# A change to a kernel

A Trainium2 kernel in Tile for eight cores. Each change is traced through the code before it is run; then its result is given, and at the end why.

## The inputs

From the reference program:

~~~python
kernel_name = 'mk_sandwich_d1_jaxref_r8_d74506'
~~~

The reference program's inputs, by name, type and shape, before any split over the cores:

~~~text
L0_attn_x: bfloat16 [16, 256, 128]
L0_attn_w_qkv: bfloat16 [384, 128]
L0_attn_b_qkv: bfloat16 [384]
L0_attn_w_o: bfloat16 [128, 128]
L0_attn_b_o: bfloat16 [128]
L0_ffn_Wqkv: bfloat16 [384, 128]
L0_ffn_bqkv: bfloat16 [384]
L0_ffn_Wo: bfloat16 [128, 128]
L0_ffn_bo: bfloat16 [128]
L0_ffn_g1: bfloat16 [128]
L0_ffn_be1: bfloat16 [128]
L0_ffn_g2: bfloat16 [128]
L0_ffn_be2: bfloat16 [128]
L0_ffn_Wg: bfloat16 [8, 128]
L0_ffn_W1: bfloat16 [8, 128, 512]
L0_ffn_b1: bfloat16 [8, 512]
L0_ffn_W2: bfloat16 [8, 512, 128]
L0_ffn_b2: bfloat16 [8, 128]
~~~

## The kernel

This version passes the check below.

~~~python
import ml_dtypes
import numpy as np
import concourse.bass as bass
import concourse.tile as tile
from concourse import mybir
from concourse.kernels.custom_comms.mesh import tile_mesh_allgather_device, tile_mesh_alltoall_device
F32 = mybir.dt.float32
BF16 = mybir.dt.bfloat16
F16 = mybir.dt.float16
ALU = mybir.AluOpType
AF = mybir.ActivationFunctionType
AX = mybir.AxisListType
EPS = 1e-5
GROUPS = [list(range(8))]
CAP = 64
def input_shard_spec():
    return {"L0_attn_x": (("core_a", "core_b", "hbm"), None, None)}
def _consts():
    p = np.arange(128)
    eye = np.eye(128)
    pos = p % 8
    bf = np.zeros((128, 7, 128), np.float32)
    bf[:, 0] = eye
    bf[:, 1] = eye - 1.0 / 128
    bf[:, 2] = p[:, None] < p[None, :]
    bf[:, 3] = 1.0
    for r in range(8):
        bf[r, 4] = pos == r
        bf[r, 5] = -30000.0 * (pos != r)
    blk = np.zeros((128, 8, 64), np.float32)
    for r in range(8):
        blk[r, r] = 1.0
    bf = np.concatenate([bf.reshape(128, -1), blk.reshape(128, -1)], 1)
    f32 = np.zeros((128, 128 + 4 + 4 + 16 + 16), np.float32)
    f32[:, 0:128] = eye - 1.0 / 128
    for k in range(4):
        f32[:, 128 + k] = (p % 32) // 8 == k
        f32[:, 132 + k] = p + 128 * k
    f32[:, 136:152] = np.tile(float(CAP) * np.arange(8), 2)[None, :]
    f32[:, 152:168] = np.tile(8.0 - np.arange(8), 2)[None, :]
    h = np.zeros((128, 512 + 256), np.float16)
    h[:, :512] = np.arange(512)[None, :]
    h[:, 512:640] = eye
    h[:, 640:768] = 1.0
    return bf.astype(ml_dtypes.bfloat16), f32, h
def kernel(tc: tile.TileContext, ins: dict, outs: list) -> None:
    nc = tc.nc
    out = outs[0]
    x = ins["L0_attn_x"]
    cb_np, cf_np, ch_np = _consts()
    cb_d = nc.inline_tensor(cb_np, name="cb")
    cf_d = nc.inline_tensor(cf_np, name="cf")
    ch_d = nc.inline_tensor(ch_np, name="ch")
    V, A, G, T = nc.vector, nc.scalar, nc.gpsimd, nc.tensor
    with (
        tc.tile_pool(name="const", bufs=1) as cp,
        tc.tile_pool(name="work", bufs=1) as wk,
        tc.tile_pool(name="rot", bufs=3) as rot,
        tc.tile_pool(name="psb", bufs=2, space=bass.MemoryType.PSUM) as psb,
        tc.tile_pool(name="psa", bufs=4, space=bass.MemoryType.PSUM) as psa,
    ):
        def acc(dt=F32, n=512):
            return psa.tile([128, n], dt, name="acc", tag="acc")
        def wt(shape, dt, name):
            return wk.tile(shape, dt, name=name)
        x0 = wt([128, 4, 128], BF16, "x0")
        for S in range(8):
            (nc.sync if S % 2 == 0 else nc.scalar).dma_start(
                out=x0[16 * S : 16 * S + 16, :, :].rearrange("p b d -> p (b d)"),
                in_=x[:, 32 * S : 32 * S + 32, :].rearrange("s (a b) d -> s a (b d)", b=4),
            )
        cb = cp.tile([128, cb_np.shape[1]], BF16, name="cb")
        G.dma_start(out=cb[:], in_=cb_d[:, :])
        ident, cen, tri, ones_b, mskl, mskr = (cb[:, 128 * k : 128 * k + 128] for k in range(6))
        blk = cb[:, 896 : 896 + 512]
        wq1 = cp.tile([128, 3, 128], BF16, name="wq1")
        G.dma_start(out=wq1[:], in_=ins["L0_attn_w_qkv"][:, :].rearrange("(t p) d -> p t d", p=128))
        brow = cp.tile([12, 128], BF16, name="brow")
        G.dma_start(out=brow[0:3, :], in_=ins["L0_attn_b_qkv"][:].rearrange("(t p) -> t p", p=128))
        cf = cp.tile([128, cf_np.shape[1]], F32, name="cf")
        G.dma_start(out=cf[:], in_=cf_d[:, :])
        wo1 = cp.tile([128, 128], BF16, name="wo1")
        nc.sync.dma_start(out=wo1[:], in_=ins["L0_attn_w_o"][:, :])
        G.dma_start(out=brow[3:6, :], in_=ins["L0_ffn_bqkv"][:].rearrange("(t p) -> t p", p=128))
        for k, nm in enumerate(("L0_attn_b_o", "L0_ffn_bo", "L0_ffn_g1", "L0_ffn_be1")):
            nc.sync.dma_start(out=brow[6 + k : 7 + k, :], in_=ins[nm][:].unsqueeze(0))
        wq2 = cp.tile([128, 3, 128], BF16, name="wq2")
        nc.sync.dma_start(out=wq2[:], in_=ins["L0_ffn_Wqkv"][:, :].rearrange("(t p) d -> p t d", p=128))
        wo2 = cp.tile([128, 128], BF16, name="wo2")
        nc.sync.dma_start(out=wo2[:], in_=ins["L0_ffn_Wo"][:, :])
        wg = cp.tile([8, 128], BF16, name="wg")
        nc.sync.dma_start(out=wg[:], in_=ins["L0_ffn_Wg"][:, :])
        gb = cp.tile([128, 4, 128], BF16, name="gb")
        for k, nm in enumerate(("L0_ffn_g1", "L0_ffn_be1", "L0_ffn_g2", "L0_ffn_be2")):
            nc.sync.dma_start(out=gb[:, k, :], in_=ins[nm][:].partition_broadcast(128))
        ch = cp.tile([128, ch_np.shape[1]], F16, name="ch")
        nc.sync.dma_start(out=ch[:], in_=ch_d[:, :])
        iota, ident16, ones16 = ch[:, 0:512], ch[:, 512:640], ch[:, 640:768]
        b1p = cp.tile([128, 4, 128], BF16, name="b1p")
        G.memset(b1p[:], 0.0)
        nc.sync.dma_start(out=b1p[0:8, :, :], in_=ins["L0_ffn_b1"][:, :].rearrange("(k e) (c f) -> (e c) k f", e=2, c=4))
        b2b = cp.tile([128, 4, 128], BF16, name="b2b")
        b2v = ins["L0_ffn_b2"][:, :].rearrange("(k e) d -> e k d", e=2)
        for e in range(2):
            nc.sync.dma_start(out=b2b[64 * e : 64 * e + 64, :, :], in_=b2v[e].partition_broadcast(64))
        w1 = cp.tile([128, 8, 512], BF16, name="w1")
        nc.sync.dma_start(out=w1[:], in_=ins["L0_ffn_W1"][:, :, :].rearrange("e d f -> d e f"))
        w2 = cp.tile([128, 32, 128], BF16, name="w2")
        nc.sync.dma_start(out=w2[:], in_=ins["L0_ffn_W2"][:, :, :].rearrange("e (c p) d -> p (e c) d", p=128))
        epsc = cp.tile([128, 1], F32, name="epsc")
        V.memset(epsc[:], EPS)
        def stats(src, n, name):
            st = wt([128, n, 6], F32, name + "_st")
            mv = wt([128, n, 2], F32, name + "_mv")
            ln = wt([128, n], F32, name + "_ln")
            rs = wt([128, n], F32, name + "_rs")
            for b in range(n):
                V.bn_stats(out=st[:, b, :], in_=src[:, b, :])
            for b in range(n):
                V.bn_aggr(out=mv[:, b, :], in_=st[:, b, :])
            A.activation(out=ln[:], in_=mv[:, :, 1], func=AF.Ln, bias=epsc[:])
            A.activation(out=rs[:], in_=ln[:], func=AF.Exp, scale=-0.5)
            return mv, rs
        def norm(eng, dst, src, mv, rs, b):
            eng.tensor_scalar(
                out=dst, in0=src, scalar1=mv[:, b, 0:1], scalar2=rs[:, b : b + 1], op0=ALU.subtract, op1=ALU.mult
            )
        a32 = wt([128, 4, 128], F32, "a32")
        a16 = wt([128, 4, 128], BF16, "a16")
        alo = wt([128, 4, 128], BF16, "alo")
        mv, rs = stats(x0, 4, "ln0")
        for b in range(4):
            norm(V, a16[:, b, :], x0[:, b, :], mv, rs, b)
        pt = acc(BF16, 1024)
        for b in range(4):
            T.transpose(pt[:, 128 * b : 128 * b + 128], a16[:, b, :], ident)
        aT = wt([128, 2, 4, 64], BF16, "aT")
        for s in range(2):
            (V.tensor_copy if s == 0 else A.copy)(
                out=aT[:, s].rearrange("p b (S a) -> p b S a", a=8),
                in_=pt[:, 0:512].rearrange("p (b S s a) -> p s b S a", b=4, S=8, s=2)[:, s],
            )
        aT = aT[:].rearrange("p s b t -> p (s b t)")
        def transpose_w(w, name):
            pt = acc(BF16, 1024)
            for t in range(3):
                T.transpose(pt[:, 128 * t : 128 * t + 128], w[:, t, :], ident)
            o = cp.tile([128, 3, 128], BF16, name=name)
            V.tensor_copy(out=o[:].rearrange("p t e -> p (t e)"), in_=pt[:, 0:384])
            return o
        wq1T = transpose_w(wq1, "wq1T")
        pb = acc(BF16, 1024)
        T.transpose(pb[:, 0:3], brow[0:3, :], ident[0:3, 0:3])
        bc1 = cp.tile([128, 3], F32, name="bc1")
        V.tensor_copy(out=bc1[:], in_=pb[:, 0:3])
        kT = wt([128, 512], BF16, "kT")
        qb = wt([128, 512], BF16, "qb")
        q4 = wt([128, 4, 512], BF16, "q4")
        vA = wt([128, 4, 16, 9], BF16, "vA")
        G.memset(vA[:, :, :, 8:9], 1.0)
        for s in range(2):
            cs = slice(256 * s, 256 * s + 256)
            pq = acc()
            T.matmul(pq[:, 0:256], lhsT=wq1T[:, 0, :], rhs=aT[:, cs], start=True, stop=True)
            pk = acc()
            T.matmul(pk[:, 0:256], lhsT=wq1T[:, 1, :], rhs=aT[:, cs], start=True, stop=True)
            V.tensor_scalar(out=qb[:, cs], in0=pq[:, 0:256], scalar1=bc1[:, 0:1], scalar2=None, op0=ALU.add)
            A.activation(out=kT[:, cs], in_=pk[:, 0:256], func=AF.Identity, bias=bc1[:, 1:2])
            for k in range(4):
                V.tensor_scalar(out=q4[:, k, cs], in0=qb[:, cs], scalar1=cf[:, 128 + k : 129 + k], scalar2=None, op0=ALU.mult)
            pv = acc()
            for m in range(2):
                t = 2 * s + m
                T.matmul(pv[:, 128 * m : 128 * m + 128], lhsT=aT[:, 128 * t : 128 * t + 128], rhs=wq1T[:, 2, :], start=True, stop=True)
            V.tensor_copy(out=vA[:, 2 * s : 2 * s + 2, :, 0:8], in_=pv[:, 0:256].rearrange("p (t h c) -> p t h c", t=2, h=16))
        pb = acc(BF16, 1024)
        T.transpose(pb[:, 0:12], brow[:], ident[0:12, 0:12])
        bc = cp.tile([128, 12], F32, name="bc")
        V.tensor_copy(out=bc[:, 0:10], in_=pb[:, 0:10])
        bcb = cp.tile([128, 12], BF16, name="bcb")
        V.tensor_copy(out=bcb[:, 0:10], in_=pb[:, 0:10])
        pw = acc()
        T.matmul(pw[:, 0:128], lhsT=wo1[:], rhs=cen, start=True, stop=True)
        wo1T = cp.tile([128, 128], BF16, name="wo1T")
        V.tensor_copy(out=wo1T[:], in_=pw[:, 0:128])
        bo1p = cp.tile([128, 128], BF16, name="bo1p")
        G.memset(bo1p[:], 0.0)
        pw = acc()
        T.matmul(pw[0:1, 0:128], lhsT=bcb[:, 2:3], rhs=wo1T[:], start=True, stop=False)
        T.matmul(pw[0:1, 0:128], lhsT=bcb[:, 6:7], rhs=cen, start=False, stop=True)
        V.tensor_copy(out=bo1p[0:1, :], in_=pw[0:1, 0:128])
        for b in range(4):
            norm(G, a32[:, b, :], x0[:, b, :], mv, rs, b)
            G.tensor_tensor(out=alo[:, b, :], in0=a32[:, b, :], in1=a16[:, b, :], op=ALU.subtract)
        SC1 = float(1.0 / np.sqrt(np.float32(128)))
        SC2 = float(1.0 / np.sqrt(32.0))
        def attention1(g):
            hT = wt([128, 2, 128], BF16, "hT%d" % g)
            pr = psa.tile([128, 512], F32, name="pr", tag="acc")
            prv = pr[:, 0:256].rearrange("p (b d) -> p b d", b=2)
            for s in range(2):
                po = acc()
                pov = po[:, 0:144].rearrange("p (h c) -> p h c", h=16)
                for ip in range(2):
                    ex = []
                    for m in range(2):
                        sc = psb.tile([128, 1024], F32, name="sc", tag="big")
                        for i2 in range(2):
                            i = 2 * ip + i2
                            T.matmul(
                                sc[:, 512 * i2 : 512 * i2 + 512].rearrange("p (j l) -> p j l", j=4),
                                lhsT=kT[32 * i : 32 * i + 32, 256 * s + 128 * m : 256 * s + 128 * m + 128],
                                rhs=q4[32 * i : 32 * i + 32, :, 256 * s + 128 * g : 256 * s + 128 * g + 128],
                                start=True, stop=True, tile_position=(32 * i, 0),
                            )
                        e = rot.tile([128, 8, 128], BF16, name="ex", tag="ex%d" % m)
                        A.activation(out=e[:].rearrange("p j l -> p (j l)"), in_=sc[:], func=AF.Exp, scale=SC1)
                        ex.append(e)
                    for ij in range(8):
                        for m in range(2):
                            T.matmul(
                                pov[:, 8 * ip + ij, :], lhsT=ex[m][:, ij, :], rhs=vA[:, 2 * s + m, 8 * ip + ij, :],
                                start=(m == 0), stop=(m == 1),
                            )
                rc = wt([128, 16], F32, "rc%d%d" % (g, s))
                V.reciprocal(out=rc[:], in_=pov[:, :, 8])
                hd = rot.tile([128, 128], BF16, name="hd", tag="hd")
                V.tensor_tensor(
                    out=hd[:].rearrange("p (h c) -> p h c", h=16), in0=pov[:, :, 0:8],
                    in1=rc[:].unsqueeze(2).to_broadcast([128, 16, 8]), op=ALU.mult,
                )
                pt = acc(BF16, 1024)
                T.transpose(pt[:, 0:128], hd[:], ident)
                V.tensor_copy(
                    out=hT[:].rearrange("p b (S s a) -> p s b S a", S=8, s=2)[:, s],
                    in_=pt[:, 0:128].rearrange("p (b S a) -> p b S a", b=2, S=8),
                )
            for b in range(2):
                T.matmul(prv[:, b, :], lhsT=ident, rhs=a16[:, 2 * g + b, :], start=True, stop=False)
                T.matmul(prv[:, b, :], lhsT=ident, rhs=alo[:, 2 * g + b, :], start=False, stop=False)
                T.matmul(prv[:, b, :], lhsT=ones_b, rhs=bo1p[:], start=False, stop=False)
                T.matmul(prv[:, b, :], lhsT=hT[:, b, :], rhs=wo1T[:], start=False, stop=True)
            mv, rs = stats(prv, 2, "ln1%d" % g)
            x1s = wt([128, 2, 128], F32, "x1s%d" % g)
            for b in range(2):
                V.scalar_tensor_tensor(
                    out=x1s[:, b, :], in0=prv[:, b, :], scalar=rs[:, b : b + 1], in1=x0[:, 2 * g + b, :], op0=ALU.mult, op1=ALU.add
                )
            return x1s
        def exchange(g, x1s):
            x1 = wt([128, 2, 128], F32, "x1%d" % g)
            tile_mesh_alltoall_device(
                tc, x1[:].rearrange("p b d -> p (b d)"), x1s[:].rearrange("p b d -> p (b d)"),
                pattern="R (S p) f -> S (R p) f", sizes={"S": 8, "R": 8, "p": 16}, replica_groups=GROUPS,
            )
            return x1
        x1s0 = attention1(0)
        x1_0 = exchange(0, x1s0)
        wq2T = transpose_w(wq2, "wq2T")
        pb = acc(BF16, 1024)
        T.transpose(pb[:, 0:128], wo2[:], ident)
        T.transpose(pb[:, 128:136], wg[:], ident[0:8, 0:8])
        wo2T = cp.tile([128, 128], BF16, name="wo2T")
        V.tensor_copy(out=wo2T[:], in_=pb[:, 0:128])
        wgT = cp.tile([128, 8], BF16, name="wgT")
        V.tensor_copy(out=wgT[:], in_=pb[:, 128:136])
        bo2p = cp.tile([128, 128], BF16, name="bo2p")
        G.memset(bo2p[:], 0.0)
        pw = acc()
        T.matmul(pw[0:1, 0:128], lhsT=bcb[:, 5:6], rhs=wo2T[:], start=True, stop=False)
        T.matmul(pw[0:1, 0:128], lhsT=bcb[:, 7:8], rhs=ident, start=False, stop=True)
        V.tensor_copy(out=bo2p[0:1, :], in_=pw[0:1, 0:128])
        wgp = cp.tile([128, 8], F32, name="wgp")
        V.tensor_scalar(out=wgp[:], in0=wgT[:], scalar1=bc[:, 8:9], scalar2=None, op0=ALU.mult)
        pw = acc()
        T.matmul(pw[:, 0:8], lhsT=cf[:, 0:128], rhs=wgp[:], start=True, stop=True)
        def split(src, name):
            hi = cp.tile([128, 8], BF16, name=name + "h")
            lo = cp.tile([128, 8], BF16, name=name + "l")
            V.tensor_copy(out=hi[:], in_=src)
            V.tensor_tensor(out=lo[:], in0=src, in1=hi[:], op=ALU.subtract)
            return hi, lo
        gch, gcl = split(pw[:, 0:8], "gc")
        pw = acc()
        T.matmul(pw[:, 0:8], lhsT=wo2[:], rhs=gch[:], start=True, stop=False)
        T.matmul(pw[:, 0:8], lhsT=wo2[:], rhs=gcl[:], start=False, stop=True)
        goh, gol = split(pw[:, 0:8], "go")
        colb = cp.tile([128, 2, 128], BF16, name="colb")
        pw = acc()
        T.matmul(pw[:, 0:1], lhsT=wo2T[:], rhs=bcb[:, 5:6], start=True, stop=True)
        bo2c = cp.tile([128, 1], F32, name="bo2c")
        V.tensor_tensor(out=bo2c[:], in0=pw[:, 0:1], in1=bc[:, 7:8], op=ALU.add)
        V.tensor_copy(out=colb[:, 0, :], in_=bo2c[:].to_broadcast([128, 128]))
        V.tensor_copy(out=colb[:, 1, :], in_=bc[:, 9:10].to_broadcast([128, 128]))
        pw = acc()
        T.matmul(pw[:, 0:8], lhsT=colb[:, 1, :], rhs=wgT[:], start=True, stop=True)
        lc = cp.tile([128, 2, 8], F32, name="lc")
        V.tensor_copy(out=lc[:], in_=pw[:, 0:8].unsqueeze(1).to_broadcast([128, 2, 8]))
        g1b, be1b, g2b, be2b = (gb[:, k, :] for k in range(4))
        q2s, v2s = [], []
        for g in range(2):
            q2 = wt([128, 4, 256], BF16, "q2%d" % g)
            G.memset(q2[:], 0.0)
            v2 = wt([128, 2, 4, 33], BF16, "v2%d" % g)
            G.memset(v2[:, :, :, 32:33], 1.0)
            q2s.append(q2)
            v2s.append(v2)
        def layer2(g, x1):
            N = lambda nm: "%s%d" % (nm, g)
            ev = V.tensor_copy if g == 0 else A.copy
            mv, rs = stats(x1, 2, N("ln2"))
            c16 = wt([128, 2, 128], BF16, N("c16"))
            c32 = wt([128, 2, 128], F32, N("c32"))
            clo = wt([128, 2, 128], BF16, N("clo"))
            for b in range(2):
                norm(V, c16[:, b, :], x1[:, b, :], mv, rs, b)
            for b in range(2):
                norm(G, c32[:, b, :], x1[:, b, :], mv, rs, b)
                G.tensor_tensor(out=clo[:, b, :], in0=c32[:, b, :], in1=c16[:, b, :], op=ALU.subtract)
            pt = acc(BF16, 1024)
            for b in range(2):
                T.transpose(pt[:, 128 * b : 128 * b + 128], c16[:, b, :], ident)
            cT = wt([128, 256], BF16, N("cT"))
            ev(out=cT[:], in_=pt[:, 0:256])
            pq = acc()
            T.matmul(pq[:, 0:256], lhsT=wq2T[:, 0, :], rhs=cT[:], start=True, stop=True)
            pk = acc()
            T.matmul(pk[:, 0:256], lhsT=wq2T[:, 1, :], rhs=cT[:], start=True, stop=True)
            q2, v2 = q2s[g], v2s[g]
            for h in range(4):
                ps = slice(32 * h, 32 * h + 32)
                if g == 1 and h % 2:
                    A.activation(out=q2[ps, h, :], in_=pq[ps, 0:256], func=AF.Identity, bias=bc[ps, 3:4])
                else:
                    V.tensor_scalar(out=q2[ps, h, :], in0=pq[ps, 0:256], scalar1=bc[ps, 3:4], scalar2=None, op0=ALU.add)
            k2 = wt([128, 256], BF16, N("k2"))
            A.activation(out=k2[:], in_=pk[:, 0:256], func=AF.Identity, bias=bc[:, 4:5])
            pv = acc()
            for b in range(2):
                T.matmul(pv[:, 128 * b : 128 * b + 128], lhsT=cT[:, 128 * b : 128 * b + 128], rhs=wq2T[:, 2, :], start=True, stop=True)
            V.tensor_copy(out=v2[:, :, :, 0:32], in_=pv[:, 0:256].rearrange("p (t h c) -> p t h c", t=2, h=4))
            po = acc()
            pov = po[:, 0:264].rearrange("p (b h c) -> p b h c", b=2, h=4)
            h2 = wt([128, 2, 128], BF16, N("h2"))
            for b in range(2):
                sc = acc()
                scv = sc[:].rearrange("p (h q) -> p h q", h=4)
                T.matmul(scv, lhsT=mskl, rhs=mskr.unsqueeze(1).to_broadcast([128, 4, 128]), start=True, stop=False)
                T.matmul(scv, lhsT=k2[:, 128 * b : 128 * b + 128], rhs=q2[:, :, 128 * b : 128 * b + 128], start=False, stop=True)
                e = rot.tile([128, 4, 128], BF16, name="e2", tag="e2")
                A.activation(out=e[:].rearrange("p h q -> p (h q)"), in_=sc[:], func=AF.Exp, scale=SC2)
                for h in range(4):
                    T.matmul(pov[:, b, h, :], lhsT=e[:, h, :], rhs=v2[:, b, h, :], start=True, stop=True)
                rc = rot.tile([128, 4], F32, name="rc2", tag="rc2")
                V.reciprocal(out=rc[:], in_=pov[:, b, :, 32])
                V.tensor_tensor(
                    out=h2[:, b, :].rearrange("p (h c) -> p h c", h=4), in0=pov[:, b, :, 0:32],
                    in1=rc[:].unsqueeze(2).to_broadcast([128, 4, 32]), op=ALU.mult,
                )
            pt = acc(BF16, 1024)
            for b in range(2):
                T.transpose(pt[:, 128 * b : 128 * b + 128], clo[:, b, :], ident)
            cTl = wt([128, 256], BF16, N("cTl"))
            ev(out=cTl[:], in_=pt[:, 0:256])
            pr = acc()
            prv = pr[:, 0:256].rearrange("p (b d) -> p b d", b=2)
            pg = acc()
            pgv = pg[:, 0:16].rearrange("p (b e) -> p b e", b=2)
            h2T = wt([128, 2, 128], BF16, N("h2T"))
            pt = acc(BF16, 1024)
            for b in range(2):
                T.transpose(pt[:, 128 * b : 128 * b + 128], h2[:, b, :], ident)
            ev(out=h2T[:].rearrange("p b d -> p (b d)"), in_=pt[:, 0:256])
            for b in range(2):
                bs = slice(128 * b, 128 * b + 128)
                T.matmul(pgv[:, b, :], lhsT=cT[:, bs], rhs=gch[:], start=True, stop=False)
                T.matmul(pgv[:, b, :], lhsT=cT[:, bs], rhs=gcl[:], start=False, stop=False)
                T.matmul(pgv[:, b, :], lhsT=cTl[:, bs], rhs=gch[:], start=False, stop=False)
                T.matmul(pgv[:, b, :], lhsT=colb[:, 0, :], rhs=gch[:], start=False, stop=False)
                T.matmul(pgv[:, b, :], lhsT=h2T[:, b, :], rhs=goh[:], start=False, stop=False)
                T.matmul(pgv[:, b, :], lhsT=h2T[:, b, :], rhs=gol[:], start=False, stop=True)
            for b in range(2):
                T.matmul(prv[:, b, :], lhsT=ident, rhs=c16[:, b, :], start=True, stop=False)
                T.matmul(prv[:, b, :], lhsT=ident, rhs=clo[:, b, :], start=False, stop=False)
                T.matmul(prv[:, b, :], lhsT=ones_b, rhs=bo2p[:], start=False, stop=False)
                T.matmul(prv[:, b, :], lhsT=h2T[:, b, :], rhs=wo2T[:], start=False, stop=True)
            mv, rs = stats(prv, 2, N("ln3"))
            u = wt([128, 2, 128], F32, N("u"))
            y16 = wt([128, 2, 128], BF16, N("y16"))
            y32 = wt([128, 2, 128], F32, N("y32"))
            for b in range(2):
                V.scalar_tensor_tensor(out=u[:, b, :], in0=prv[:, b, :], scalar=mv[:, b, 0:1], in1=g1b, op0=ALU.subtract, op1=ALU.mult)
            lg = wt([128, 2, 8], F32, N("lg"))
            mx = wt([128, 2], F32, N("mx"))
            oh = wt([128, 2, 8], BF16, N("oh"))
            sl = wt([128, 2, 8], F32, N("sl"))
            slot = wt([128, 2], F32, N("slot"))
            rank8 = cf[:, 152:168].rearrange("p (b e) -> p b e", b=2)
            bc8 = lambda t: t[:].unsqueeze(2).to_broadcast([128, 2, 8])
            V.tensor_tensor(out=lg[:], in0=pgv, in1=bc8(rs), op=ALU.mult)
            V.tensor_tensor(out=lg[:], in0=lg[:], in1=lc[:], op=ALU.add)
            V.tensor_reduce(out=mx[:], in_=lg[:], axis=AX.X, op=ALU.max)
            V.tensor_tensor(out=lg[:], in0=lg[:], in1=bc8(mx), op=ALU.is_ge)
            V.tensor_tensor(out=lg[:], in0=lg[:], in1=rank8, op=ALU.mult)
            V.tensor_reduce(out=mx[:], in_=lg[:], axis=AX.X, op=ALU.max)
            V.tensor_tensor(out=oh[:], in0=rank8, in1=bc8(mx), op=ALU.is_equal)
            for b in range(2):
                V.scalar_tensor_tensor(out=y16[:, b, :], in0=u[:, b, :], scalar=rs[:, b : b + 1], in1=be1b, op0=ALU.mult, op1=ALU.add)
                G.tensor_scalar(out=y32[:, b, :], in0=u[:, b, :], scalar1=rs[:, b : b + 1], scalar2=None, op0=ALU.mult)
                G.tensor_tensor(out=y32[:, b, :], in0=y32[:, b, :], in1=be1b, op=ALU.add)
            pp = acc()
            ppv = pp[:, 0:16].rearrange("p (b e) -> p b e", b=2)
            T.matmul(pp[:, 0:16], lhsT=tri, rhs=oh[:].rearrange("p b e -> p (b e)"), start=True, stop=False, skip_group_check=True)
            T.matmul(ppv[:, 1, :], lhsT=ones_b, rhs=oh[:, 0, :], start=False, stop=True, skip_group_check=True)
            V.tensor_tensor(out=sl[:], in0=ppv, in1=cf[:, 136:152].rearrange("p (b e) -> p b e", b=2), op=ALU.add)
            V.tensor_tensor(out=sl[:], in0=sl[:], in1=oh[:], op=ALU.mult)
            V.tensor_reduce(out=slot[:], in_=sl[:], axis=AX.X, op=ALU.add)
            D = wt([128, 2, 512], BF16, N("D"))
            dg = wt([128, 2, 128], F16, N("dg"))
            for b in range(2):
                V.tensor_scalar(out=D[:, b, :], in0=iota, scalar1=slot[:, b : b + 1], scalar2=None, op0=ALU.is_equal)
            for b in range(2):
                V.tensor_scalar(out=dg[:, b, :], in0=ident16, scalar1=slot[:, b : b + 1], scalar2=None, op0=ALU.mult)
            pd = acc()
            for b in range(2):
                T.matmul(pd[:], lhsT=y16[:, b, :], rhs=D[:, b, :], start=(b == 0), stop=(b == 1))
            xd = wt([128, 512], BF16, N("xd"))
            A.copy(out=xd[:, 0:256], in_=pd[:, 0:256])
            V.tensor_copy(out=xd[:, 256:512], in_=pd[:, 256:512])
            ps = acc()
            T.matmul(ps[:, 0:256], lhsT=ones16, rhs=dg[:].rearrange("p b t -> p (b t)"), start=True, stop=True)
            slb = wt([128, 256], F16, N("slb"))
            A.copy(out=slb[:], in_=ps[:, 0:256])
            DT = wt([128, 4, 256], BF16, N("DT"))
            for k in range(4):
                V.tensor_scalar(out=DT[:, k, :], in0=slb[:], scalar1=cf[:, 132 + k : 133 + k], scalar2=None, op0=ALU.is_equal)
            osb = wt([128, 4, 128], BF16, N("osb"))
            pm = psa.tile([128, 512], F32, name="pm", tag="acc")
            pmv = pm[:, 0:256].rearrange("p (b d) -> p b d", b=2)
            for k in range(4):
                ph = acc()
                T.matmul(ph[:], lhsT=b1p[:, k, :], rhs=blk, start=True, stop=False, skip_group_check=True)
                for e2 in range(2):
                    e = 2 * k + e2
                    for c in range(4):
                        o = 256 * e2 + 64 * c
                        T.matmul(
                            ph[:, o : o + 64], lhsT=w1[:, e, 128 * c : 128 * c + 128], rhs=xd[:, 64 * e : 64 * e + 64],
                            start=False, stop=(e2 == 1 and c == 3), skip_group_check=True,
                        )
                he = rot.tile([128, 2, 4, 64], BF16, name="he", tag="he")
                hev = he[:].rearrange("p e c t -> p (e c t)")
                if k % 2:
                    A.activation(out=hev, in_=ph[:], func=AF.Relu)
                else:
                    V.tensor_scalar(out=hev, in0=ph[:], scalar1=0.0, scalar2=None, op0=ALU.max)
                po = acc()
                for c in range(4):
                    for e2 in range(2):
                        T.matmul(
                            po[64 * e2 : 64 * e2 + 64, 0:128], lhsT=he[:, e2, c, :], rhs=w2[:, 4 * (2 * k + e2) + c, :],
                            start=(c == 0), stop=(c == 3), tile_position=(0, 64 * e2),
                        )
                V.tensor_tensor(out=osb[:, k, :], in0=po[:, 0:128], in1=b2b[:, k, :], op=ALU.add)
                for b in range(2):
                    T.matmul(
                        pmv[:, b, :], lhsT=DT[:, k, 128 * b : 128 * b + 128], rhs=osb[:, k, :],
                        start=(k == 0 and b == 0), stop=(k == 3), skip_group_check=True,
                    )
            z = wt([128, 2, 128], F32, N("z"))
            V.tensor_tensor(out=z[:], in0=pmv, in1=y32[:], op=ALU.add)
            mv, rs = stats(z, 2, N("ln4"))
            z4 = wt([128, 2, 128], F32, N("z4"))
            for b in range(2):
                V.scalar_tensor_tensor(out=z[:, b, :], in0=z[:, b, :], scalar=mv[:, b, 0:1], in1=g2b, op0=ALU.subtract, op1=ALU.mult)
            for b in range(2):
                V.scalar_tensor_tensor(out=z4[:, b, :], in0=z[:, b, :], scalar=rs[:, b : b + 1], in1=be2b, op0=ALU.mult, op1=ALU.add)
            mv, rs = stats(z4, 2, N("ln5"))
            for b in range(2):
                V.tensor_scalar(out=z4[:, b, :], in0=z4[:, b, :], scalar1=mv[:, b, 0:1], scalar2=None, op0=ALU.subtract)
            fin = wt([128, 2, 128], BF16, N("fin"))
            for b in range(2):
                V.scalar_tensor_tensor(out=fin[:, b, :], in0=z4[:, b, :], scalar=rs[:, b : b + 1], in1=x1[:, b, :], op0=ALU.mult, op1=ALU.add)
            return fin
        def gather(g, fin):
            al = wt([128, 8, 256], BF16, "al%d" % g)
            tile_mesh_allgather_device(tc, al[:], fin[:].rearrange("p b d -> p (b d)"), "R p f -> S p R f", replica_groups=GROUPS)
            ov = out[:, :, :].rearrange("s (R a g b) d -> g R s a (b d)", R=8, a=8, g=2)[g]
            for R in range(8):
                (nc.sync if R % 2 else nc.scalar).dma_start(out=ov[R], in_=al[:, R, :])
        x1s1 = attention1(1)
        x1_1 = exchange(1, x1s1)
        f0 = layer2(0, x1_0)
        gather(0, f0)
        f1 = layer2(1, x1_1)
        gather(1, f1)
~~~

## The check

Each version is built for the chip and then run in the instruction-level simulator with its race detector on. The run must end, and the outputs must be finite and agree with the reference within bounds. A version can fail by a data race, a semaphore race, a deadlock, NaN or inf, wrong values, a read of memory that it has not written, or a refusal by the build. The simulator fills memory that was never written with NaN and refuses most reads of bytes that still belong to an earlier tile. Tile gives a tile its slot at its first write; tiles of one tag take their slots in the order in which the code first writes them, while other ready work may be reordered; a deadlock over slots is found when the kernel is built. The race detector takes semaphore waits and drains, with what follows from them, as order. Queue order serves between TensorE's matmuls and transposes, except in the row-tile case below; on another engine it does not order a compute instruction's write after an earlier compute instruction's read, whatever the distance. It also counts as data races, when nothing orders them, two engines on one PSUM bank and 32-partition quadrant, reads included; two matmuls from different row tiles of one tiling mode into one bank and quadrant; and two Pool instructions in which different Q7 cores both read or both write the same 16 partitions, the cores being counted from each operand's start partition. A wait on an engine's compute instruction covers its earlier compute instructions. Most reads of SBUF or PSUM bytes last written under another tensor's name are refused, padding included.

## Change 1, to the kernel above

~~~diff
--- before.py
+++ after.py
@@ -1,3 +1,4 @@
+from contextlib import ExitStack
 import ml_dtypes
 import numpy as np
 import concourse.bass as bass
@@ -12,6 +13,7 @@
 AX = mybir.AxisListType
 EPS = 1e-5
 GROUPS = [list(range(8))]
+LN_EXP_SET = 6
 CAP = 64
 def input_shard_spec():
     return {"L0_attn_x": (("core_a", "core_b", "hbm"), None, None)}
@@ -56,32 +58,43 @@
         tc.tile_pool(name="const", bufs=1) as cp,
         tc.tile_pool(name="work", bufs=1) as wk,
         tc.tile_pool(name="rot", bufs=3) as rot,
-        tc.tile_pool(name="psb", bufs=2, space=bass.MemoryType.PSUM) as psb,
-        tc.tile_pool(name="psa", bufs=4, space=bass.MemoryType.PSUM) as psa,
+        tc.tile_pool(name="psa", bufs=2, space=bass.MemoryType.PSUM) as psa,
+        tc.tile_pool(name="psp", bufs=1, space=bass.MemoryType.PSUM) as psp,
+        ExitStack() as st1,
     ):
+        A.add_instruction(
+            mybir.InstLoadActFuncSet(
+                name=nc.get_next_instruction_name(), engine=mybir.EngineType.Activation,
+                act_func_set_id=LN_EXP_SET, ins=[], outs=[],
+            )
+        )
+        psb = st1.enter_context(tc.tile_pool(name="psb", bufs=2, space=bass.MemoryType.PSUM))
         def acc(dt=F32, n=512):
             return psa.tile([128, n], dt, name="acc", tag="acc")
+        def bank(which, dt=F32, n=512):
+            return psp.tile([128, n], dt, name=which, tag=which)
         def wt(shape, dt, name):
             return wk.tile(shape, dt, name=name)
         x0 = wt([128, 4, 128], BF16, "x0")
-        for S in range(8):
-            (nc.sync if S % 2 == 0 else nc.scalar).dma_start(
-                out=x0[16 * S : 16 * S + 16, :, :].rearrange("p b d -> p (b d)"),
-                in_=x[:, 32 * S : 32 * S + 32, :].rearrange("s (a b) d -> s a (b d)", b=4),
+        for s in range(2):
+            (nc.sync, nc.scalar)[s].dma_start(
+                out=x0[:].rearrange("(S s a) b d -> s S a (b d)", S=8, s=2)[s],
+                in_=x[s].rearrange("(S a b) d -> S a (b d)", S=8, a=8),
             )
         cb = cp.tile([128, cb_np.shape[1]], BF16, name="cb")
-        G.dma_start(out=cb[:], in_=cb_d[:, :])
+        nc.sync.dma_start(out=cb[:, 0:256], in_=cb_d[:, 0:256])
         ident, cen, tri, ones_b, mskl, mskr = (cb[:, 128 * k : 128 * k + 128] for k in range(6))
         blk = cb[:, 896 : 896 + 512]
         wq1 = cp.tile([128, 3, 128], BF16, name="wq1")
-        G.dma_start(out=wq1[:], in_=ins["L0_attn_w_qkv"][:, :].rearrange("(t p) d -> p t d", p=128))
+        nc.scalar.dma_start(out=wq1[:], in_=ins["L0_attn_w_qkv"][:, :].rearrange("(t p) d -> p t d", p=128))
         brow = cp.tile([12, 128], BF16, name="brow")
-        G.dma_start(out=brow[0:3, :], in_=ins["L0_attn_b_qkv"][:].rearrange("(t p) -> t p", p=128))
+        nc.sync.dma_start(out=brow[0:3, :], in_=ins["L0_attn_b_qkv"][:].rearrange("(t p) -> t p", p=128))
         cf = cp.tile([128, cf_np.shape[1]], F32, name="cf")
         G.dma_start(out=cf[:], in_=cf_d[:, :])
         wo1 = cp.tile([128, 128], BF16, name="wo1")
         nc.sync.dma_start(out=wo1[:], in_=ins["L0_attn_w_o"][:, :])
-        G.dma_start(out=brow[3:6, :], in_=ins["L0_ffn_bqkv"][:].rearrange("(t p) -> t p", p=128))
+        nc.sync.dma_start(out=cb[:, 256:], in_=cb_d[:, 256:])
+        nc.sync.dma_start(out=brow[3:6, :], in_=ins["L0_ffn_bqkv"][:].rearrange("(t p) -> t p", p=128))
         for k, nm in enumerate(("L0_attn_b_o", "L0_ffn_bo", "L0_ffn_g1", "L0_ffn_be1")):
             nc.sync.dma_start(out=brow[6 + k : 7 + k, :], in_=ins[nm][:].unsqueeze(0))
         wq2 = cp.tile([128, 3, 128], BF16, name="wq2")
@@ -194,52 +207,67 @@
             G.tensor_tensor(out=alo[:, b, :], in0=a32[:, b, :], in1=a16[:, b, :], op=ALU.subtract)
         SC1 = float(1.0 / np.sqrt(np.float32(128)))
         SC2 = float(1.0 / np.sqrt(32.0))
+        ahead = {}
         def attention1(g):
-            hT = wt([128, 2, 128], BF16, "hT%d" % g)
-            pr = psa.tile([128, 512], F32, name="pr", tag="acc")
+            hT = wt([128, 256], BF16, "hT%d" % g)
+            po = bank("po")
+            pov = po[:, 0:288].rearrange("p (h c) -> p h c", h=32)
+            pr = acc() if g == 0 else bank("pr")
             prv = pr[:, 0:256].rearrange("p (b d) -> p b d", b=2)
+            steps = [(s, ip, m) for s in range(2) for ip in range(2) for m in range(2)]
+            sct = {}
+            def scores(t):
+                s, ip, m = steps[t]
+                sc = sct[t] = psb.tile([128, 1024], F32, name="sc", tag="big")
+                for i2 in range(2):
+                    i = 2 * ip + i2
+                    T.matmul(
+                        sc[:, 512 * i2 : 512 * i2 + 512].rearrange("p (j l) -> p j l", j=4),
+                        lhsT=kT[32 * i : 32 * i + 32, 256 * s + 128 * m : 256 * s + 128 * m + 128],
+                        rhs=q4[32 * i : 32 * i + 32, :, 256 * s + 128 * g : 256 * s + 128 * g + 128],
+                        start=True, stop=True, tile_position=(32 * i, 0),
+                    )
+            if g == 0:
+                scores(0)
+                scores(1)
+            else:
+                sct.update(ahead)
+            for t, (s, ip, m) in enumerate(steps):
+                e = rot.tile([128, 8, 128], BF16, name="ex", tag="ex")
+                A.activation(out=e[:].rearrange("p j l -> p (j l)"), in_=sct[t][:], func=AF.Exp, scale=SC1)
+                if t + 2 < 8:
+                    scores(t + 2)
+                elif g == 0:
+                    g = 1
+                    sct, keep = {}, sct
+                    scores(t - 6)
+                    ahead.update(sct)
+                    g, sct = 0, keep
+                for ij in range(8):
+                    h = 8 * ip + ij
+                    T.matmul(
+                        pov[:, 16 * s + h, :], lhsT=e[:, ij, :], rhs=vA[:, 2 * s + m, h, :],
+                        start=(t == 0 and ij == 0), stop=(m == 1), skip_group_check=True,
+                    )
+            for b in range(2):
+                T.matmul(prv[:, b, :], lhsT=ident, rhs=a16[:, 2 * g + b, :], start=(b == 0), stop=False, skip_group_check=True)
+                T.matmul(prv[:, b, :], lhsT=ident, rhs=alo[:, 2 * g + b, :], start=False, stop=False, skip_group_check=True)
+                T.matmul(prv[:, b, :], lhsT=ones_b, rhs=bo1p[:], start=False, stop=False, skip_group_check=True)
+            rc = wt([128, 32], F32, "rc%d" % g)
+            V.reciprocal(out=rc[:], in_=pov[:, :, 8])
+            hd = wt([128, 32, 8], BF16, "hd%d" % g)
+            V.tensor_tensor(out=hd[:], in0=pov[:, :, 0:8], in1=rc[:].unsqueeze(2).to_broadcast([128, 32, 8]), op=ALU.mult)
+            pt = acc(BF16, 1024)
             for s in range(2):
-                po = acc()
-                pov = po[:, 0:144].rearrange("p (h c) -> p h c", h=16)
-                for ip in range(2):
-                    ex = []
-                    for m in range(2):
-                        sc = psb.tile([128, 1024], F32, name="sc", tag="big")
-                        for i2 in range(2):
-                            i = 2 * ip + i2
-                            T.matmul(
-                                sc[:, 512 * i2 : 512 * i2 + 512].rearrange("p (j l) -> p j l", j=4),
-                                lhsT=kT[32 * i : 32 * i + 32, 256 * s + 128 * m : 256 * s + 128 * m + 128],
-                                rhs=q4[32 * i : 32 * i + 32, :, 256 * s + 128 * g : 256 * s + 128 * g + 128],
-                                start=True, stop=True, tile_position=(32 * i, 0),
-                            )
-                        e = rot.tile([128, 8, 128], BF16, name="ex", tag="ex%d" % m)
-                        A.activation(out=e[:].rearrange("p j l -> p (j l)"), in_=sc[:], func=AF.Exp, scale=SC1)
-                        ex.append(e)
-                    for ij in range(8):
-                        for m in range(2):
-                            T.matmul(
-                                pov[:, 8 * ip + ij, :], lhsT=ex[m][:, ij, :], rhs=vA[:, 2 * s + m, 8 * ip + ij, :],
-                                start=(m == 0), stop=(m == 1),
-                            )
-                rc = wt([128, 16], F32, "rc%d%d" % (g, s))
-                V.reciprocal(out=rc[:], in_=pov[:, :, 8])
-                hd = rot.tile([128, 128], BF16, name="hd", tag="hd")
-                V.tensor_tensor(
-                    out=hd[:].rearrange("p (h c) -> p h c", h=16), in0=pov[:, :, 0:8],
-                    in1=rc[:].unsqueeze(2).to_broadcast([128, 16, 8]), op=ALU.mult,
+                T.transpose(pt[:, 128 * s : 128 * s + 128], hd[:, 16 * s : 16 * s + 16, :].rearrange("p h c -> p (h c)"), ident)
+            V.tensor_copy(
+                out=hT[:].rearrange("p (n s a) -> p s n a", s=2, a=8),
+                in_=pt[:, 0:256].rearrange("p (s n a) -> p s n a", s=2, a=8),
+            )
+            for b in range(2):
+                T.matmul(
+                    prv[:, b, :], lhsT=hT[:, 128 * b : 128 * b + 128], rhs=wo1T[:], start=False, stop=True, skip_group_check=True
                 )
-                pt = acc(BF16, 1024)
-                T.transpose(pt[:, 0:128], hd[:], ident)
-                V.tensor_copy(
-                    out=hT[:].rearrange("p b (S s a) -> p s b S a", S=8, s=2)[:, s],
-                    in_=pt[:, 0:128].rearrange("p (b S a) -> p b S a", b=2, S=8),
-                )
-            for b in range(2):
-                T.matmul(prv[:, b, :], lhsT=ident, rhs=a16[:, 2 * g + b, :], start=True, stop=False)
-                T.matmul(prv[:, b, :], lhsT=ident, rhs=alo[:, 2 * g + b, :], start=False, stop=False)
-                T.matmul(prv[:, b, :], lhsT=ones_b, rhs=bo1p[:], start=False, stop=False)
-                T.matmul(prv[:, b, :], lhsT=hT[:, b, :], rhs=wo1T[:], start=False, stop=True)
             mv, rs = stats(prv, 2, "ln1%d" % g)
             x1s = wt([128, 2, 128], F32, "x1s%d" % g)
             for b in range(2):
~~~

### Trace

1. Hunks in order.
 - Import of `ExitStack` and `LN_EXP_SET = 6`: names only.
 - Pools: `psa` 4 to 2 slots, new `psp` (tags `po`, `pr`, one slot each), `psb` opened through `st1`; one table load on ACT.
 - `x0`: eight loads become two, one per `s`.
 - `cb` loaded in two column ranges on sync; `wq1` moved to the scalar queue; `brow` rows to sync.
 - `attention1`: one `po` bank with 32 heads of 9 columns, scores issued two steps ahead, `ahead` carrying two score tiles from g=0 to g=1, one `ex` tag, one merged `hd`, one `hT` copy.

2. PSUM space. `psa` takes 2 banks, `psp` 2, and `psb` 2 slots of 4 KiB, which is 4 banks. The total is 8 of 8, so it fits. `st1` is entered last and exits first, so `psb` opened inside it closes before the others.

3. Do two `acc` slots deadlock? Projections: `pq` and `pk` are live, and `pv` needs one back. `qb` reads `pq` and `kT` reads `pk`, and neither needs `pv`. In attention with g=0, `pr` and then `pt` occupy both slots; `pt` goes after the `hT` copy and `pr` after `x1s`. In `layer2`, sc0, po and sc1: sc0 is freed by its Exp. The first writes then run pt(clo), pt(h2), pg, pr; `pg` and `pr` are both held until `lg` and `u`, which need no further bank. In the expert loop at k=0, `ph`=A and `po`=B; `he` frees A, `pm` takes A; `osb` frees B, ph1 takes B, `he` frees B, po1 takes B. At k=3 the same pattern holds with `pm` in A. At most two are ever needed at once, so no cycle forms.

4. `scores` and `ahead`. `scores` reads `g` and `sct` as cells of `attention1`. At t=0 it issues step 2; at t=5, step 7. At t=6, `t + 2 < 8` fails and g==0, so `sct, keep = {}, sct` and `scores(0)` runs with g=1; `ahead` gets key 0; `g, sct = 0, keep` restores the dictionary holding key 7. At t=7, key 1 is added. With g=1, `sct.update(ahead)` supplies both, and t=0 issues step 2. Slot order: the tile for g=1, step 0 follows step 6's tile and is released by that tile's Exp, written before it in the code. Step 1 follows step 7. Nothing else uses `psb`, so holding both slots across the exchange blocks nobody.

5. Can row tiles meet in one bank? Within one `sc`, i2=0 and i2=1 go to separate 512-column banks. Reuse of a slot by another row tile, such as i=2 at step 2 after i=0 at step 0, waits for the Exp reading the old tile, and that Exp waited for its matmuls. The order goes through ACT, not the PE queue.

6. Accumulation in `pov`. 32·9 = 288 columns, 1152 bytes, one bank. Only t=0, ij=0 has `start`. The Trainium skill's PSUM page says that this clears the bits of the whole bank over the written quadrants, here all four, and that later matmuls without it overwrite where the bit is clear. At t=0, ij=1 columns 9..17 are overwritten; at t=1 (m=1) they accumulate; at t=4 (s=1) columns 144 and up are first written; t=7 adds the last. The clearing matmul comes first in queue order. In `prv` only b=0's first matmul starts; b=1's columns 128..255 find clear bits. The sums agree with the earlier version.

7. Head and token layout. `hd[:, 16*s:16*s+16]` transposes into `pt[:, 128s:128s+128]`. The copy sends column 128s+8n+a to 16n+8s+a with n = 8b+S, which is 128b+16S+8s+a, the former mapping. `rc` and `hd` each take one PSUM input. `e` has three slots, each freed by its eight matmuls.

8. Constants. Columns 0..255 of `cb` hold `ident` and `cen`; columns 256 and up bring the rest, including `blk`. All of `brow` rows 0..9 still have writers. The queues are HWDGE with no cast. Id 6 is not shown to be the ln-and-exp set; the Trainium skill says that the back end puts a load before every activation needing one.

9. The `x0` loads. The destination is `x0[:].rearrange("(S s a) b d -> s S a (b d)", S=8, s=2)[s]`. A row is 512 bf16 elements, 1024 bytes. For s=0 the pattern is [16 rows, 8], [1 row, 8], [1, 512]. The dims `S` and `a` cannot merge, since 16 differs from 8, so dim 1 steps whole partitions. Does a DMA honour that? The Trainium skill's DMA page says that an SBUF-side pattern whose non-leading dim steps whole partitions builds and runs but mis-addresses: the partition comes from dim 0 only, and later steps stay within that partition's row. The removed code gave each load 16 consecutive partitions from dim 0. The exempt case, a shape register, does not appear in the printed lines.

10. Following that rule: s=0 reaches partitions 0, 16, ..., 112 only. For S=0, a=0 lands in `x0`; a=1 lands 1024 bytes on, past the end of the `x0` row; a=7 lands 7168 bytes on, in other tiles. s=1 reaches 8, 24, ..., 120. So 16 of 128 partitions of `x0` are written and 112 are not. `V.bn_stats(out=st[:, b, :], in_=src[:, b, :])` reads all 128 first. Partition 1 was never written.

11. Whether the simulator follows the chip here or takes the flat index is not settled by printed lines. With flat indexing, s=0, S=1, a=2 lands on partition 18 = 16+0+2 from token 32+8 onward, the right place, and every other change closes.

12. Weighing. Slots, banks, flags and layouts close. The one open place is the `x0` destination, met before any arithmetic. By the chip's rule its first visible failure is `bn_stats` reading unwritten partitions, ahead of NaN in outputs. The forecast is a read of unwritten memory, with a substantial chance of a pass should the flat index be honoured.

Verdict before the run: it reads memory that it has not written, or goes out of bounds (chance of passing: 45 in 100).

### Result

The version read memory that it had not written, or went out of bounds.

~~~text
concourse.bass_interp.WorkerFailure: Worker process crashed during simulation: 1 (exit code 1), 2 (exit code 1), 3 (exit code 1), 4 (exit code 1), 5 (exit code 1), 6 (exit code 1), 7 (exit code 1), 8 (exit code 1)
Worker 1 raised ValueError: x0_113: access pattern [[8192, 8], [1, 4096]] at element offset 0, with 2-byte elements, spans bytes [0, 8192) of each partition, counted from the tensor's first byte there, but the tensor's bytes there are [0, 1024). On trn2 a run past the end does not wrap into the next partition: it lands on whatever is allocated after the tensor in the same one. Keep the access inside the tensor, or allocate one tensor that covers the whole range
(The other workers' errors are in this exception's `raised`, and on stderr.)
~~~

## Trying a fix

Steps 9 and 10 found it. In the message, step 8192 is 16 rows of 512 elements, count 8 is `S`, and 4096 elements is `a` merged with the row: 8192 bytes against `x0`'s 1024. Sixteen consecutive partitions per load keep the partition step in dim 0.

~~~diff
--- before.py
+++ after.py
@@ -77,8 +77,8 @@
             return wk.tile(shape, dt, name=name)
         x0 = wt([128, 4, 128], BF16, "x0")
-        for s in range(2):
-            (nc.sync, nc.scalar)[s].dma_start(
-                out=x0[:].rearrange("(S s a) b d -> s S a (b d)", S=8, s=2)[s],
-                in_=x[s].rearrange("(S a b) d -> S a (b d)", S=8, a=8),
+        for S in range(8):
+            (nc.sync if S % 2 == 0 else nc.scalar).dma_start(
+                out=x0[16 * S : 16 * S + 16, :, :].rearrange("p b d -> p (b d)"),
+                in_=x[:, 32 * S : 32 * S + 32, :].rearrange("s (a b) d -> s a (b d)", b=4),
             )
         cb = cp.tile([128, cb_np.shape[1]], BF16, name="cb")
~~~

Each load now has 16 partitions in dim 0 and 512 elements, 1024 bytes, along each, so eight loads fill all 128 partitions without leaving a row. The form passed in the first kernel. PSUM stays at 8 banks of 8, and the other DMA lines keep later dims inside a row. The remaining risk is a fault hidden until now: two `acc` slots, the `pov` flags, the scores issued ahead or the inserted table load. A pass is likely. Chance of passing: 85 in 100.

The patched version passed the check.

The run confirms the cause and the cure: the `x0` access is no longer refused, and nothing hidden behind it failed. The patched version was not run on a chip. The patch writes no waits of its own. It gives up one part of the change, the merge of eight `x0` loads into two. The printed code shows no other DMA with this slip, and the rest of the change stands.

## Why change 1 failed

The deciding rule is that only dim 0 of an SBUF-side DMA pattern selects partitions, and later dims stay inside the partition. It comes from the DMA page that step 9 cites, and the message states it for the run past the end. Before the change, the slice `x0[16 * S : 16 * S + 16, :, :]` protected these lines.

A chip would be harmed: by that page such a DMA builds, runs and writes into unrelated SBUF bytes. This was not run here.

The trace in hindsight. The forecast was right. Step 9 decided it, with the rule that the partition comes from dim 0 only. Step 9's 1024-byte row, and step 10's offset 7168 and 16 partitions per pair of loads, recount correctly.

Step 12 misplaces the first failure: it has "its first visible failure is `bn_stats` reading unwritten partitions". Step 10's account of what the chip's rule leaves unwritten stands. In fact the DMA access itself was refused, so the report gives the load's destination pattern, not a read by `bn_stats`.

Step 11's doubt is settled: the simulator applies the same-partition reading and does not honour the flat index. Step 3's closure on slots held, since a deadlock over slots is found when the kernel is built and this version reached the simulation. The failing run does not show some other closures, such as the accumulation flags and the table id, but the patched version passes with those lines unchanged.

To carry over. When DMAs are merged by rearranging an SBUF tile's partition axis, check that only dim 0 of the resulting pattern steps partitions; a second dim stepping whole rows runs along the same partition past the tensor's end. A destination walked through a DGE shape register is exempt.
